# A change to a kernel

A Trainium2 kernel in raw Bass. Each change is traced through the code before it is run; then its result is given, and at the end why.

## The inputs

The reference program's inputs, by name, type and shape:

~~~text
x: float32 [2, 256, 128]
ctx_1024: float32 [2, 512, 128]
L0_attn_w_qkv: float32 [16, 3, 128, 64]
L0_attn_w_o: float32 [1024, 128]
L0_xattn_sim_alpha: float32 [1]
L0_xattn_sim_beta: float32 [1]
L0_ffn_W1: float32 [8, 128, 512]
L0_ffn_b1: float32 [8, 512]
L0_ffn_W2: float32 [8, 512, 128]
L0_ffn_b2: float32 [8, 128]
L0_ffn_Wr: float32 [128, 8]
L0_ffn_br: float32 [8]
~~~

## The kernel

This version passes the check below. Parts that the changes do not touch are left out, as marked.

~~~python
from contextlib import ExitStack
import concourse.bass as bass
from concourse import mybir
F32 = mybir.dt.float32
F32R = mybir.dt.float32r
U32 = mybir.dt.uint32
ALU = mybir.AluOpType
ACT = mybir.ActivationFunctionType
AX_X = mybir.AxisListType.X
P = 128
EPS = 1e-5
def decoder_layer(nc, x, ctx, w_qkv, w_o, sim_alpha, sim_beta, W1, b1, W2, b2, Wr, br, out):
    B, S, D = x.shape
    H, _, _, N = w_qkv.shape
    K = ctx.shape[1]
    E, _, HID = W1.shape
    T = B * S
    TT = T // P
    QT = S // P
    KT = K // P
    PAIRS = H // 2
    STEPS = B * PAIRS
    UNITS = 2 * STEPS
    HC = HID // P
    CH = E * HC
    NE = B * E
    BIASED = 1
    NQK, NP, NPT, NHID, NW, NS = 3, 4, 4, 8, 4, 3
    SCALE = float(N) ** -0.5
    assert D == P and N == 64 and S == 256 and B == 2 and K == 512 and HID == 512 and HC == 4
    with ExitStack() as stack:
        def sb(name, shape, dt=F32):
            return stack.enter_context(nc.sbuf_tensor(name, shape, dt))
        def sem(name):
            return stack.enter_context(nc.semaphore(name))
        ident = sb("ident", [P, P])
# ... lines 37 to 39 left out
        xr = sb("xr", [P, TT, D])
        ctx_sb = sb("ctx_sb", [P, B * KT, D])
        ctxT = sb("ctxT", [P, B, K])
        wqkv = sb("wqkv", [P, 3, H * N])
        wo = sb("wo", [P, PAIRS, D])
        ab = sb("ab", [P, 2])
        nab = sb("nab", [P, 4])
# ... lines 47 to 58 left out
        rstd = sb("rstd", [P, 3, TT])
        xn = sb("xn", [P, TT, D])
        xaT = sb("xaT", [P, T])
        xnT = sb("xnT", [P, T])
        xThi = sb("xThi", [P, T], F32R)
# ... lines 64 to 97 left out
        wgtT = sb("wgtT", [E, T])
        hid = sb("hid", [P, NHID, 2, S])
        bank = [stack.enter_context(nc.psum_tensor(f"bank{n}", [P, 512], F32)) for n in range(8)]
        bank_scores, bank_turned = bank[0:3], bank[3:5]
        bank_proj, bank_o, bank_m = bank[5:8]
        bank_hidden = [bank[2], bank[0], bank[1], bank[3]]
        bank_expert = [bank_proj, bank_o]
        ONE_TURNED = 20
        bank_x = bank_turned[1]
        bank_cross = [bank_m, bank_x]
        def proj_bank(s):
            return bank_turned[1] if s == 1 else bank_proj
        def turned(u):
            return bank_turned[u % 2 if u < ONE_TURNED else 0]
        def norm_bank(m):
            return bank_x if NORMS[m][0] == 2 else bank_m
        ld_ctx, ld_wo, ld_ab, ld_small, ld_b1 = (sem(n) for n in ("ld_ctx", "ld_wo", "ld_ab", "ld_small", "ld_b1"))
        ld_x = [sem(f"ld_x{b}") for b in range(B)]
        ld_w = [sem(f"ld_w{n}") for n in range(8)]
        ld_w1 = [sem(f"ld_w1_{n}") for n in range(E)]
        ld_w2 = [sem(f"ld_w2_{n}") for n in range(E)]
        stored = sem("stored")
        identity_ready = sem("identity_ready")
        zeroed = sem("zeroed")
# ... lines 122 to 131 left out
        xT_psum = sem("xT_psum")
        xaT_ready = sem("xaT_ready")
        ctxT_psum = sem("ctxT_psum")
        ctxT_ready = sem("ctxT_ready")
        b1T_psum = sem("b1T_psum")
        b1_ready = sem("b1_ready")
        x2nT_ready = sem("x2nT_ready")
        x3nT_ready = sem("x3nT_ready")
        x3_split = sem("x3_split")
        v_psum = sem("v_psum")
        v_ready = sem("v_ready")
        proj_psum = sem("proj_psum")
        qk_ready = sem("qk_ready")
        scores_ready = sem("scores_ready")
        max_ready = sem("max_ready")
        exp_ready = sem("exp_ready")
        rden_ready = sem("rden_ready")
        probs_ready = sem("probs_ready")
        pT_psum = sem("pT_psum")
        pT_ready = sem("pT_ready")
# ... lines 152 to 166 left out
        xout_psum = sem("xout_psum")
        x2_ready = sem("x2_ready")
        logit_psum = sem("logit_psum")
        shift_ready = sem("shift_ready")
# ... lines 171 to 177 left out
        h_ready = sem("h_ready")
        eo_psum = sem("eo_psum")
        summed = sem("summed")
        x_t = x.rearrange("b (t p) d -> p (b t) d", p=P)
        out_t = out.rearrange("b (t p) d -> p (b t) d", p=P)
        HALF = H * N // 2
        QUART = HALF // 2
        WPIECES = [(0, 0, QUART), (1, 0, QUART), (2, 0, HALF), (0, QUART, QUART), (1, QUART, QUART),
                   (2, HALF, HALF), (0, HALF, HALF), (1, HALF, HALF)]
        QPIECES = [n for n, piece in enumerate(WPIECES) if piece[0] == 0]
        VPIECES = [(0, 0), (1, 0), (0, 1), (1, 1), (2, 0), (3, 0), (2, 1), (3, 1)]
        NORMS = [(0, 0), (0, 1), (1, 0), (2, 0), (1, 1), (2, 1)]
        block = stack.enter_context(nc.Block())
        @block.sync
        def _(sp):
            def piece(n):
                a, first, count = WPIECES[n]
                sp.dma_start(wqkv[:, a, first:first + count].rearrange("p (h n) -> p h n", n=N),
                             w_qkv[first // N:(first + count) // N, a].rearrange("h d n -> d h n")).then_inc(ld_w[n], 16)
            def first_layer(e):
                if e >= NW:
                    sp.wait_ge(elo_ready, e - NW + 1)
                sp.dma_start(w1raw[:, e % NW], W1[e]).then_inc(ld_w1[e], 16)
            sp.dma_start(xr[:, 0:QT], x_t[:, 0:QT]).then_inc(ld_x[0], 16)
            for n in range(len(WPIECES)):
                piece(n)
            first_layer(0)
            sp.dma_start(ctx_sb[:, :, :], ctx.rearrange("b (c p) d -> p (b c) d", p=P)).then_inc(ld_ctx, 16)
            for e in range(1, NW):
                first_layer(e)
            sp.dma_start(b1r[:, :], b1.rearrange("e (c p) -> (e c) p", p=P)).then_inc(ld_b1, 16)
            sp.dma_start(wo[:, :, :], w_o.rearrange("(c p) d -> p c d", p=P)).then_inc(ld_wo, 16)
            sp.dma_start(ab[:, 0:1], sim_alpha.partition_broadcast(P)).then_inc(ld_ab, 16)
            sp.dma_start(ab[:, 1:2], sim_beta.partition_broadcast(P)).then_inc(ld_ab, 16)
            sp.dma_start(b2s[:, :], b2).then_inc(ld_small, 16)
            sp.dma_start(wr[:, :], Wr).then_inc(ld_small, 16)
            sp.dma_start(brb[:, :], br.partition_broadcast(P)).then_inc(ld_small, 16)
            for e in range(NW, E):
                first_layer(e)
            for e in range(E):
                sp.dma_start(w2[:, e], W2[e].rearrange("(c p) d -> p c d", p=P)).then_inc(ld_w2[e], 16)
            for t in range(TT):
                sp.wait_ge(summed, QT * (E * (t // QT + 1) - 1) + t % QT + 1)
                sp.dma_start(out_t[:, t], xr[:, t]).then_inc(stored, 16)
            sp.wait_ge(stored, 16 * TT)
        @block.gpsimd
        def _(pool):
            def scale_queries(m):
                n = QPIECES[m]
                _, first, count = WPIECES[n]
                pool.wait_ge(ld_w[n], 16)
                nc.gpsimd.tensor_scalar(wqkv[:, 0, first:first + count], wqkv[:, 0, first:first + count], SCALE, 1.0,
                                        ALU.mult, ALU.mult).then_inc(wq_scaled, 1)
            def split_hi(e):
                pool.wait_ge(ld_w1[e], 16)
                nc.gpsimd.tensor_copy(w1hi[:, e], w1raw[:, e % NW]).then_inc(ehi_ready, 1)
            def split_lo(e):
                pool.wait_ge(ehi_ready, e + 1)
                nc.gpsimd.tensor_tensor(w1lo[:, e], w1raw[:, e % NW], w1hi[:, e].bitcast(F32), ALU.subtract)\
                    .then_inc(elo_ready, 1)
            def root(m):
                n, b = NORMS[m]
                pool.wait_ge(var_ready, m + 1)
                nc.gpsimd.tensor_tensor(rstd[:, n, b * QT:(b + 1) * QT], vare[:, n, b * QT:(b + 1) * QT],
                                        half[:, :], ALU.pow).then_inc(rstd_ready, 1)
            def normalise(u):
                pool.wait_ge(rden_ready, u + 1)
                for t in range(QT):
                    last = nc.gpsimd.tensor_scalar(probs[:, u % NP, t], probs[:, u % NP, t], rden[:, u, t:t + 1], 1.0,
                                                   ALU.mult, ALU.mult)
                last.then_inc(probs_ready, 1)
            def offset_exponential(t):
                pool.wait_ge(expn_ready, t + 1)
                nc.gpsimd.tensor_scalar(expn[:, t % QT], expn[:, t % QT], -1.0, -1.0, ALU.mult, ALU.add)\
                    .then_inc(offset_ready, 1)
            def sigmoid(q):
                b, c2 = q // 2, q % 2
                pool.wait_ge(tanh_ready, q + 1)
                half_rows = thT[:, 2 * c2:2 * c2 + 2].rearrange("p c s -> p (c s)")
                nc.gpsimd.tensor_scalar(half_rows, half_rows, 0.5, 0.5, ALU.mult, ALU.add).then_inc(sim_ready, 1)
            def one_hot(t):
                pool.wait_ge(index_ready, t + 1)
                if t >= QT:
                    pool.wait_ge(agg_psum, 2)
                if t == 0:
                    pool.wait_ge(iota_ready, 1)
                nc.gpsimd.tensor_scalar(mask[:, t % QT], iota_k[:, :], idxf[:, t:t + 1], None, ALU.is_equal)\
                    .then_inc(mask_ready, 1)
            nc.gpsimd.memset(ident[:, :], 0.0).then_inc(zeroed, 1)
            nc.gpsimd.memset(half[:, :], -0.5).then_inc(const_ready, 1)
            nc.gpsimd.memset(ones[:, :], 1.0).then_inc(const_ready, 1)
            pool.wait_ge(zeroed, 1)
            nc.gpsimd.affine_select(out=ident[:, :], in_=ident[:, :], compare_op=ALU.not_equal, fill=1.0,
                                    base=0, pattern=[[-1, P]], channel_multiplier=1).then_inc(identity_ready, 1)
            pool.wait_ge(const_ready, 2)
# ... lines 273 to 276 left out
            nc.gpsimd.iota(iota_k[:, :], [[1, K]], base=0, channel_multiplier=0,
                           allow_small_or_imprecise_dtypes=True).then_inc(iota_ready, 1)
            scale_queries(2)
            for i in range(STEPS):
# ... lines 281 to 308 left out
        @block.scalar
        def _(act):
            act.dma_start(xr[:, QT:TT], x_t[:, QT:TT]).then_inc(ld_x[1], 16)
            def copy_xaT(b):
                act.wait_ge(xT_psum, b + 1)
                nc.scalar.activation(xaT[:, b * S:(b + 1) * S], bank_m[:, 0:S], ACT.Copy).then_inc(xaT_ready, 1)
            def copy_v(n):
                act.wait_ge(v_psum, n + 1)
                t, h2 = VPIECES[n]
                nc.scalar.activation(v[:, t, h2 * HALF:(h2 + 1) * HALF], bank_m[:, 0:HALF], ACT.Copy).then_inc(v_ready, 1)
            def exponentials(u):
                act.wait_ge(max_ready, u + 1)
                if u >= NP:
                    act.wait_ge(pT_psum, u - NP + 1)
                for t in range(QT):
                    last = nc.scalar.activation(probs[:, u % NP, t], bank_scores[u % NS][:, t * S:(t + 1) * S], ACT.Exp,
                                                bias=nmax[:, u, t:t + 1], accum_out=den[:, u, t:t + 1])
                last.then_inc(exp_ready, 1)
            def copy_turned(u):
                act.wait_ge(pT_psum, u + 1)
                if u >= NPT:
                    act.wait_ge(av_done, (u - NPT) // 2 + 1)
                nc.scalar.activation(probsT[:, u % NPT].rearrange("p c s -> p (c s)"), turned(u)[:, :],
                                     ACT.Copy).then_inc(pT_ready, 1)
            def copy_x2nT(b):
                act.wait_ge(xT_psum, (3, 5)[b])
                nc.scalar.activation(xnT[:, b * S:(b + 1) * S], bank_m[:, 0:S], ACT.Copy).then_inc(x2nT_ready, 1)
            def sim_exponential(t):
                act.wait_ge(const_ready, 3)
                act.wait_ge(sim_psum, t + 1)
                if t >= QT:
                    act.wait_ge(mask_ready, t - QT + 1)
                nc.scalar.activation(expn[:, t % QT], bank_cross[t % QT][:, :], ACT.Exp, scale=nab[:, 0:1],
                                     bias=nab[:, 1:2]).then_inc(expn_ready, 1)
            def simT_tanh(q):
                b, c2 = q // 2, q % 2
                act.wait_ge(simT_psum, q + 1)
                if b:
                    act.wait_ge(xout_psum, b)
                nc.scalar.activation(thT[:, 2 * c2:2 * c2 + 2].rearrange("p c s -> p (c s)"), bank_cross[c2][:, :], ACT.Tanh,
                                     scale=nab[:, 2:3], bias=nab[:, 3:4]).then_inc(tanh_ready, 1)
            def copy_x3nT(b):
                act.wait_ge(xT_psum, (4, 6)[b])
                nc.scalar.activation(xnT[:, b * S:(b + 1) * S], bank_x[:, 0:S], ACT.Copy).then_inc(x3nT_ready, 1)
            def router_tanh(b):
                act.wait_ge(shift_ready, b + 1)
                nc.scalar.activation(lth[:, b * QT:(b + 1) * QT], lsh[:, b * QT:(b + 1) * QT], ACT.Tanh, scale=0.5)\
                    .then_inc(lth_ready, 1)
            def gelu(p):
                if p == 0:
                    act.wait_ge(b1_ready, 1)
                act.wait_ge(h_psum, p + 1)
                if p >= NHID:
                    act.wait_ge(eo_psum, (p - NHID) // 2 + 1)
                for i in range(2):
                    c = 2 * (p % (2 * E)) + i
                    last = nc.scalar.activation(hid[:, p % NHID, i], bank_hidden[p % 4][:, i * S:(i + 1) * S], ACT.Gelu,
                                                bias=b1s[:, c:c + 1])
                last.then_inc(h_ready, 1)
            copy_xaT(0)
            for i in range(STEPS + 1):
                if i == 11:
                    copy_x2nT(0)
                if i == 12:
                    simT_tanh(0)
                if i < STEPS:
                    exponentials(2 * i)
                if i == 0:
                    copy_v(0)
                if i == 1:
                    copy_xaT(1)
                    copy_v(1)
                if i == 11:
                    sim_exponential(0)
                    sim_exponential(1)
                if i == 12:
                    simT_tanh(1)
                if i >= 1:
                    copy_turned(2 * i - 2)
                if i == 16:
# ... lines 389 to 393 left out
                if i == 15:
                    copy_x3nT(0)
            for n in range(NE):
                if n == 2:
                    copy_x2nT(1)
                if n == 3:
                    sim_exponential(2)
                    sim_exponential(3)
                gelu(2 * n)
                if n == 7:
                    router_tanh(1)
                gelu(2 * n + 1)
                if n == 3:
                    simT_tanh(2)
                    simT_tanh(3)
                if n == 6:
                    copy_x3nT(1)
        @block.tensor
        def _(pe):
            def turn_tiles(m, src):
                b = NORMS[m][1]
                if m == 1:
                    pe.wait_ge(v_ready, 1)
                if NORMS[m][0] == 2:
                    pe.wait_ge(outk_ready, 2 * b + 2)
                for g in range(QT):
                    pe.wait_ge(norm_ready, m * QT + g + 1)
                    last = nc.tensor.transpose(norm_bank(m)[:, g * P:(g + 1) * P], src[:, b * QT + g], ident[:, :])
                last.then_inc(xT_psum, 1)
            def project_v(n):
                t, h2 = VPIECES[n]
                pe.wait_ge(xaT_ready, 1 if n == 0 else 2)
                if h2 == 0:
                    pe.wait_ge(ld_w[2], 16)
                else:
                    pe.wait_ge(ld_w[5], 16)
                if n >= 1:
                    pe.wait_ge(v_ready, n)
                if n == 6:
                    pe.wait_ge(ctxT_ready, 1)
                if n == 7:
                    pe.wait_ge(ctxT_ready, 2)
                nc.tensor.matmul(bank_m[:, 0:HALF], xaT[:, t * P:(t + 1) * P], wqkv[:, 2, h2 * HALF:(h2 + 1) * HALF],
                                 start=True, stop=True).then_inc(v_psum, 1)
            def project(s):
                b, j = s // PAIRS, s % PAIRS
                pe.wait_ge(xaT_ready, b + 1)
                if j < PAIRS // 4:
                    pe.wait_ge(wq_scaled, 1)
                    pe.wait_ge(ld_w[1], 16)
                elif j < PAIRS // 2:
                    pe.wait_ge(wq_scaled, 2)
                    pe.wait_ge(ld_w[4], 16)
                else:
                    pe.wait_ge(wq_scaled, 3)
                    pe.wait_ge(ld_w[7], 16)
                if s >= 2:
                    pe.wait_ge(qk_ready, s)
                for a in range(2):
                    last = nc.tensor.matmul(proj_bank(s)[:, a * S:(a + 1) * S], wqkv[:, a, j * P:(j + 1) * P],
                                            xaT[:, b * S:(b + 1) * S], start=True, stop=True)
                last.then_inc(proj_psum, 1)
            def scores(s):
                pe.wait_ge(qk_ready, s + 1)
                if s >= 1:
                    pe.wait_ge(exp_ready, 2 * s - 1)
                for t in range(QT):
                    for hh in range(2):
                        u, r = 2 * s + hh, slice(hh * N, (hh + 1) * N)
                        last = nc.tensor.matmul(bank_scores[u % NS][:, t * S:(t + 1) * S], qk[r, s % NQK, t * P:(t + 1) * P],
                                                qk[r, s % NQK, S:2 * S], start=True, stop=True)
                        if t == QT - 1:
                            last.then_inc(scores_ready, 1)
            def turn(u):
                pe.wait_ge(probs_ready, u + 1)
                if u == 1:
                    pe.wait_ge(qk_ready, 2)
                if u > ONE_TURNED:
                    pe.wait_ge(pT_ready, u)
                elif u >= 2:
                    pe.wait_ge(pT_ready, u - 1)
                for c in range(QT):
                    for t in range(QT):
                        last = nc.tensor.transpose(turned(u)[:, c * S + t * P:c * S + (t + 1) * P],
                                                   probs[:, u % NP, t, c * P:(c + 1) * P], ident[:, :])
                last.then_inc(pT_psum, 1)
            def attend(s):
                b, j = s // PAIRS, s % PAIRS
                pe.wait_ge(pT_ready, 2 * s + 2)
                pe.wait_ge(v_ready, 4 * b + (2 if j < PAIRS // 2 else 4))
                if s >= 1:
                    pe.wait_ge(oT_ready, s)
                for c in range(QT):
                    for hh in range(2):
                        h = 2 * j + hh
                        last = nc.tensor.matmul(bank_o[hh * N:(hh + 1) * N, 0:S], v[:, b * QT + c, h * N:(h + 1) * N],
                                                probsT[:, (2 * s + hh) % NPT, c], start=(c == 0), stop=(c == QT - 1))
                last.then_inc(av_done, 1)
            def project_out(b, first, count):
                if first == 0:
                    if b == 0:
                        pe.wait_ge(b1_ready, 1)
                        pe.wait_ge(ld_wo, 16)
                    else:
                        pe.wait_ge(x2_ready, b)
                for j in range(first, first + count):
                    s = b * PAIRS + j
                    pe.wait_ge(oT_ready, s + 1)
                    for g in range(QT):
                        last = nc.tensor.matmul(bank_m[:, g * P:(g + 1) * P], oT[:, s, g * P:(g + 1) * P], wo[:, j],
                                                start=(j == 0 and g == 0), stop=(j == PAIRS - 1), skip_group_check=True)
                if first + count == PAIRS:
                    last.then_inc(out_done, 1)
            def turn_context(b):
                pe.wait_ge(ld_ctx, 16)
                pe.wait_ge(v_ready, 6 + b)
                for c in range(KT):
                    last = nc.tensor.transpose(bank_m[:, c * P:(c + 1) * P], ctx_sb[:, b * KT + c], ident[:, :])
                last.then_inc(ctxT_psum, 1)
            def turn_b1():
                pe.wait_ge(ld_b1, 16)
                pe.wait_ge(v_ready, 8)
                nc.tensor.transpose(bank_m[:, 0:CH], b1r[:, :], ident[0:CH, 0:CH]).then_inc(b1T_psum, 1)
            def similarity(t):
                pe.wait_ge(x2nT_ready, t // QT + 1)
                if t == 1:
                    pe.wait_ge(pT_ready, ONE_TURNED)
                if t == TT - 1:
                    pe.wait_ge(bias_ready, 1)
                nc.tensor.matmul(bank_cross[t % QT][:, :], xnT[:, t * P:(t + 1) * P], ctxT[:, t // QT], start=True, stop=True)\
                    .then_inc(sim_psum, 1)
            def similarity_turned(q):
                b, c2 = q // 2, q % 2
                pe.wait_ge(expn_ready, q + 1)
                for i in range(2):
                    c = 2 * c2 + i
                    last = nc.tensor.matmul(bank_cross[c2][:, i * S:(i + 1) * S], ctxT[:, b, c * P:(c + 1) * P],
                                            xnT[:, b * S:(b + 1) * S], start=True, stop=True)
                last.then_inc(simT_psum, 1)
            def aggregate(b):
                pe.wait_ge(xm_ready, QT * (b + 1))
                pe.wait_ge(mask_ready, QT * (b + 1))
                for c in range(KT):
# ... lines 537 to 539 left out
                    for g in range(QT):
                        m = mask[:, g, c * P:(c + 1) * P]
                        nc.tensor.matmul(bank_cross[c2][:, at:at + D + 2], m, xmhi[:, g], start=(g == 0), stop=False)
                        last = nc.tensor.matmul(bank_cross[c2][:, at:at + D], m, xmlo[:, g], start=False, stop=(g == QT - 1))
                    if i == 1:
                        last.then_inc(agg_psum, 1)
            def cross_out(b):
                for c in range(KT):
                    pe.wait_ge(outk_ready, 2 * b + c // 2 + 1)
                    pe.wait_ge(sim_ready, 2 * b + c // 2 + 1)
                    for g in range(QT):
                        last = nc.tensor.matmul(bank_m[:, g * P:(g + 1) * P], thT[:, c, g * P:(g + 1) * P], outk[:, c],
                                                start=(c == 0 and g == 0), stop=(c == KT - 1), skip_group_check=True)
                last.then_inc(xout_psum, 1)
            def logits(b):
                pe.wait_ge(x3nT_ready, b + 1)
                pe.wait_ge(ld_small, 48)
                for g in range(QT):
                    t = b * QT + g
                    last = nc.tensor.matmul(bank_x[:, g * E:(g + 1) * E], xnT[:, t * P:(t + 1) * P], wr[:, :],
                                            start=True, stop=True)
                last.then_inc(logit_psum, 1)
            def turn_weights(b):
                pe.wait_ge(wgt_ready, b + 1)
                for g in range(QT):
                    last = nc.tensor.transpose(bank_x[0:E, g * P:(g + 1) * P], wgt[:, b * QT + g], ident[:, :])
                last.then_inc(wgtT_psum, 1)
            def biases(b):
                pe.wait_ge(wgtT_ready, b + 1)
                for g in range(QT):
                    t = b * QT + g
                    last = nc.tensor.matmul(bank_x[:, g * P:(g + 1) * P], wgtT[:, t * P:(t + 1) * P], b2s[:, :],
                                            start=True, stop=True)
                last.then_inc(bias_psum, 1)
            def hidden(p):
# ... lines 575 to 577 left out
                if p < 3:
                    pe.wait_ge(exp_ready, UNITS - 2 + p)
                elif p == 3:
                    pe.wait_ge(pT_ready, UNITS)
                else:
                    pe.wait_ge(h_ready, p - 3)
                if b == 0:
                    pe.wait_ge(elo_ready, e + 1)
                tok = slice(b * S, (b + 1) * S)
                for i in range(2):
                    cols = slice((p % 2 * 2 + i) * P, (p % 2 * 2 + i + 1) * P)
                    dst = bank_hidden[p % 4][:, i * S:(i + 1) * S]
                    nc.tensor.matmul(dst, w1hi[:, e, cols], xThi[:, tok], start=True, stop=False)
                    nc.tensor.matmul(dst, w1hi[:, e, cols], xTlo[:, tok], start=False, stop=False)
                    last = nc.tensor.matmul(dst, w1lo[:, e, cols], xThi[:, tok], start=False, stop=True)
                last.then_inc(h_psum, 1)
            def expert_out(n):
                b, e = n // E, n % E
                pe.wait_ge(h_ready, 2 * n + 2)
                if b == 0:
                    pe.wait_ge(ld_w2[e], 16)
                if n == 0:
                    pe.wait_ge(qk_ready, STEPS)
                elif n == 1:
                    pe.wait_ge(oT_ready, STEPS)
                else:
                    pe.wait_ge(summed, QT * (n - 1))
                for g in range(QT):
                    for c in range(HC):
                        last = nc.tensor.matmul(bank_expert[n % 2][:, g * P:(g + 1) * P],
                                                hid[:, (2 * n + c // 2) % NHID, c % 2, g * P:(g + 1) * P], w2[:, e, c],
                                                start=(c == 0), stop=(c == HC - 1))
                last.then_inc(eo_psum, 1)
            pe.wait_ge(identity_ready, 1)
            turn_tiles(0, xn)
            project(0)
            project(1)
            for i in range(STEPS):
                scores(i)
                if i == 14:
                    aggregate(0)
                if i >= 2:
                    attend(i - 2)
                if i == 11:
                    similarity(0)
                    similarity(1)
                if i == 12:
                    similarity_turned(1)
                if i >= 1:
                    turn(2 * i - 2)
                if i == 0:
                    project_v(0)
                    turn_tiles(1, xn)
                if 1 <= i < 8:
                    project_v(i)
                if i == 8:
                    project_out(0, 0, 3)
                if i + 2 < STEPS:
                    project(i + 2)
                if i == 9:
                    project_out(0, 7, 1)
                if i >= 1:
                    turn(2 * i - 1)
                if i == 5:
                    turn_context(0)
                if i == 6:
                    turn_context(1)
                if i == 7:
                    turn_b1()
                if i == 8:
                    project_out(0, 3, 4)
                if i == 10:
                    turn_tiles(2, xn)
                if i == 11:
                    similarity_turned(0)
                if i == 14:
                    cross_out(0)
                if i == 15:
                    turn_tiles(3, xn)
            project_out(1, 0, 6)
            attend(STEPS - 2)
            logits(0)
            turn(UNITS - 2)
            hidden(0)
            turn(UNITS - 1)
            hidden(1)
            project_out(1, 6, 1)
            attend(STEPS - 1)
            hidden(2)
            project_out(1, 7, 1)
            hidden(3)
            for n in range(NE):
                if n == 0:
                    turn_weights(0)
# ... lines 672 to 675 left out
                expert_out(n)
                if n + 2 < NE:
                    hidden(2 * n + 4)
                if n == 0:
                    turn_tiles(4, xn)
                if n == 4:
                    cross_out(1)
                if n == 5:
                    turn_tiles(5, xn)
                if n + 2 < NE:
                    hidden(2 * n + 5)
                if n == 2:
# ... lines 688 to 698 left out
        def _(dve):
            steps = [0]
            step_of = {}
            def done(ins):
                steps[0] += 1
                ins.then_inc(step_done, 1)
                return steps[0]
            def after(step):
                dve.wait_ge(step_done, step)
            def layernorm_stats(m, src):
                n, b = NORMS[m]
                for t in range(b * QT, (b + 1) * QT):
                    s = done(nc.vector.bn_stats(stats[:, n, t], src[:, t]))
                after(s)
                for t in range(b * QT, (b + 1) * QT):
                    s = done(nc.vector.bn_aggr(mv[:, n, t], stats[:, n, t]))
                after(s)
                nc.vector.tensor_scalar(vare[:, n, b * QT:(b + 1) * QT], mv[:, n, b * QT:(b + 1) * QT, 1], EPS, None,
                                        ALU.add).then_inc(var_ready, 1)
            def layernorm_apply(m, src, dst):
                n, b = NORMS[m]
                dve.wait_ge(rstd_ready, m + 1)
                for t in range(b * QT, (b + 1) * QT):
                    nc.vector.tensor_scalar(dst[:, t], src[:, t], mv[:, n, t, 0:1], rstd[:, n, t:t + 1],
                                            ALU.subtract, ALU.mult).then_inc(norm_ready, 1)
            def copy_qk(s):
                dve.wait_ge(proj_psum, s + 1)
                if s >= NQK:
                    dve.wait_ge(scores_ready, 2 * (s - NQK) + 2)
                nc.vector.tensor_copy(qk[:, s % NQK], proj_bank(s)[:, :]).then_inc(qk_ready, 1)
            def copy_v(n):
                dve.wait_ge(v_psum, n + 1)
                t, h2 = VPIECES[n]
                nc.vector.tensor_copy(v[:, t, h2 * HALF:(h2 + 1) * HALF], bank_m[:, 0:HALF]).then_inc(v_ready, 1)
            def row_max(u):
                dve.wait_ge(scores_ready, u + 1)
                nc.vector.tensor_reduce(nmax[:, u], bank_scores[u % NS].rearrange("p (t s) -> p t s", s=S), AX_X, ALU.max,
                                        negate=True).then_inc(max_ready, 1)
            def reciprocal(u):
                dve.wait_ge(exp_ready, u + 1)
                nc.vector.reciprocal(rden[:, u], den[:, u]).then_inc(rden_ready, 1)
            def copy_o(s):
                dve.wait_ge(av_done, s + 1)
                nc.vector.tensor_copy(oT[:, s], bank_o[:, 0:S]).then_inc(oT_ready, 1)
            def residual(b):
                dve.wait_ge(out_done, b + 1)
                g = slice(b * QT, (b + 1) * QT)
                nc.vector.tensor_tensor(xr[:, g], bank_m[:, 0:S].rearrange("p (t d) -> p t d", d=D), xr[:, g],
                                        ALU.add).then_inc(x1_ready, 1)
                dve.wait_ge(x1_ready, b + 1)
                layernorm_stats(2 + 2 * b, xr)
            def add_normalised(b):
                m = 2 + 2 * b
                g = slice(b * QT, (b + 1) * QT)
                dve.wait_ge(norm_ready, QT * (m + 1))
                step_of["normalised added", b] = done(nc.vector.tensor_tensor(xr[:, g], xr[:, g], xn[:, g], ALU.add))
            def largest(t):
                dve.wait_ge(offset_ready, t + 1)
                step_of["largest", t] = done(nc.vector.max(top8[:, t], expn[:, t % QT]))
            def choose(t):
                after(step_of["largest", t])
                s = done(nc.vector.max_index(idx8[:, t], top8[:, t], expn[:, t % QT]))
                step_of["similarity", t] = done(nc.vector.reciprocal(smax[:, t:t + 1], top8[:, t, 0:1]))
                after(s)
                nc.vector.tensor_copy(idxf[:, t:t + 1], idx8[:, t, 0:1]).then_inc(index_ready, 1)
            def weight_token(t):
                g = t % QT
                after(step_of["similarity", t])
                if t >= QT:
                    dve.wait_ge(agg_psum, 2)
                s = done(nc.vector.tensor_scalar(xm[:, g], xn[:, t], smax[:, t:t + 1], -1.0, ALU.mult, ALU.mult))
                after(s)
                after(done(nc.vector.tensor_copy(xmhi[:, g, 0:D], xm[:, g])))
                nc.vector.tensor_tensor(xmlo[:, g], xm[:, g], xmhi[:, g, 0:D].bitcast(F32), ALU.subtract).then_inc(xm_ready, 1)
# ... lines 773 to 786 left out
            def cross_residual(b):
                g = slice(b * QT, (b + 1) * QT)
                dve.wait_ge(xout_psum, b + 1)
                after(step_of["normalised added", b])
                nc.vector.tensor_tensor(xr[:, g], bank_m[:, 0:S].rearrange("p (t d) -> p t d", d=D), xr[:, g],
                                        ALU.add).then_inc(x2_ready, 1)
                dve.wait_ge(x2_ready, b + 1)
                layernorm_stats(3 + 2 * b, xr)
            def split_x3(b):
                tok = slice(b * S, (b + 1) * S)
                dve.wait_ge(x3nT_ready, b + 1)
                after(done(nc.vector.tensor_copy(xThi[:, tok], xnT[:, tok])))
                nc.vector.tensor_tensor(xTlo[:, tok], xnT[:, tok], xThi[:, tok].bitcast(F32), ALU.subtract)\
                    .then_inc(x3_split, 1)
# ... lines 801 to 826 left out
            def copy_wgtT(b):
                dve.wait_ge(wgtT_psum, b + 1)
                nc.vector.tensor_copy(wgtT[:, b * S:(b + 1) * S], bank_x[0:E, 0:S]).then_inc(wgtT_ready, 1)
            def scale_and_offset():
                dve.wait_ge(ld_ab, 32)
                nc.vector.tensor_scalar(nab[:, 0:2], ab[:, :], -1.0, None, ALU.mult)
                nc.vector.tensor_scalar(nab[:, 2:4], ab[:, :], 0.5, None, ALU.mult).then_inc(const_ready, 1)
            def copy_context(b):
                dve.wait_ge(ctxT_psum, b + 1)
                nc.vector.tensor_copy(ctxT[:, b], bank_m[:, :]).then_inc(ctxT_ready, 1)
            def copy_b1():
                dve.wait_ge(b1T_psum, 1)
                nc.vector.tensor_copy(b1s[:, :], bank_m[:, 0:CH]).then_inc(b1_ready, 1)
            def add_biases(b, n):
                dve.wait_ge(bias_psum, b + 1)
                if n:
                    dve.wait_ge(summed, QT * n)
                g = slice(b * QT, (b + 1) * QT)
                nc.vector.tensor_tensor(xr[:, g], bank_x[:, 0:S].rearrange("p (t d) -> p t d", d=D), xr[:, g],
                                        ALU.add).then_inc(bias_ready, 1)
            def weight_expert(n):
                b, e = n // E, n % E
                dve.wait_ge(eo_psum, n + 1)
                if e == 0:
                    dve.wait_ge(wgt_ready, b + 1)
                    dve.wait_ge(x2_ready, b + 1)
                if e == BIASED:
                    dve.wait_ge(bias_ready, b + 1)
                for g in range(QT):
                    t = b * QT + g
                    if e:
                        dve.wait_ge(summed, QT * (n - 1) + g + 1)
                    nc.vector.scalar_tensor_tensor(out=xr[:, t], in0=bank_expert[n % 2][:, g * P:(g + 1) * P],
                                                   scalar=wgt[:, t, e:e + 1], in1=xr[:, t], op0=ALU.mult, op1=ALU.add)\
                        .then_inc(summed, 1)
            dve.wait_ge(ld_x[0], 16)
            layernorm_stats(0, xr)
            layernorm_apply(0, xr, xn)
            dve.wait_ge(ld_x[1], 16)
            layernorm_stats(1, xr)
            copy_qk(0)
            copy_qk(1)
            layernorm_apply(1, xr, xn)
            dve.wait_ge(const_ready, 2)
            nc.vector.tensor_copy(xmhi[:, :, D:D + 2], ones[:, :].unsqueeze(1).to_broadcast([P, QT, 2])).then_inc(ones_ready, 1)
            for i in range(STEPS + 2):
                if i == 6:
                    copy_context(0)
                if i == 7:
                    copy_context(1)
                if i == 8:
                    copy_b1()
                    scale_and_offset()
                if i == 15:
                    cross_residual(0)
                if i == 16:
                    split_x3(0)
                if i < STEPS:
                    row_max(2 * i)
                    row_max(2 * i + 1)
                if i == 10:
                    layernorm_apply(2, xr, xn)
                if i == 13:
                    weight_token(1)
                if i == 14:
                    context_rows(0)
                if i == 15:
                    layernorm_apply(3, xr, xn)
                if i == 17:
                    router_weights(0)
                if 0 <= i - 2 < STEPS:
                    copy_o(i - 2)
                if i == 16:
                    router_shift(0)
                if i == 11:
                    add_normalised(0)
                if i < STEPS:
                    reciprocal(2 * i)
                if i == 12:
                    largest(1)
                    choose(1)
                if 2 <= i < 8:
                    copy_v(i)
                if i + 2 < STEPS:
                    copy_qk(i + 2)
                if i == 12:
                    weight_token(0)
                if i < STEPS:
                    reciprocal(2 * i + 1)
                if i == 9:
                    residual(0)
                if i == 11:
                    largest(0)
                    choose(0)
            residual(1)
            copy_wgtT(0)
            layernorm_apply(4, xr, xn)
            for n in range(NE):
                weight_expert(n)
                if n == 0:
# ... lines 927 to 938 left out
                if n == 4:
                    cross_residual(1)
                    layernorm_apply(5, xr, xn)
                if n == 5:
                    split_x3(1)
# ... lines 944 to 951 left out
_INS = ["x", "ctx_1024", "L0_attn_w_qkv", "L0_attn_w_o", "L0_xattn_sim_alpha", "L0_xattn_sim_beta",
        "L0_ffn_W1", "L0_ffn_b1", "L0_ffn_W2", "L0_ffn_b2", "L0_ffn_Wr", "L0_ffn_br"]
def kernel(**inputs):
# ... lines 955 to 959 left out
    for name in _INS:
        a = np.ascontiguousarray(inputs[name])
        arrays[name] = a
        args.append(nc.dram_tensor(name, a.shape, mybir.dt.from_np(a.dtype), kind="ExternalInput").ap())
    out = nc.dram_tensor("out", inputs["x"].shape, F32, kind="ExternalOutput").ap()
    decoder_layer(nc, *args, out)
    r = run_bass_kernel_spmd(nc, [arrays], core_ids=[0])
    return r.results[0]["out"]
~~~

## The check

Each version is built for the chip and then run in the instruction-level simulator with its race detector on. The run must end, and the outputs must be finite and agree with the reference within bounds. A version can fail by a data race, a semaphore race, a deadlock, NaN or inf, wrong values, a read of memory that it has not written, or a refusal by the build. The simulator fills memory that was never written with NaN and refuses most reads of bytes that still belong to an earlier tile.

## Change 1, to the kernel above

~~~diff
--- before.py
+++ after.py
@@ -105,10 +105,14 @@
         ONE_TURNED = 20
         bank_x = bank_turned[1]
         bank_cross = [bank_m, bank_x]
+        def v_bank(n):
+            return bank_o if n in (1, 3) else bank_m
         def proj_bank(s):
             return bank_turned[1] if s == 1 else bank_proj
         def turned(u):
             return bank_turned[u % 2 if u < ONE_TURNED else 0]
+        def expert_bank(n, g):
+            return bank_m if (n, g) == (NE - 1, 1) else bank_expert[n % 2]
         def norm_bank(m):
             return bank_x if NORMS[m][0] == 2 else bank_m
         ld_ctx, ld_wo, ld_ab, ld_small, ld_b1 = (sem(n) for n in ("ld_ctx", "ld_wo", "ld_ab", "ld_small", "ld_b1"))
@@ -139,7 +143,8 @@
         x3nT_ready = sem("x3nT_ready")
         x3_split = sem("x3_split")
         v_psum = sem("v_psum")
-        v_ready = sem("v_ready")
+        v_first = sem("v_first")
+        v_rest = sem("v_rest")
         proj_psum = sem("proj_psum")
         qk_ready = sem("qk_ready")
         scores_ready = sem("scores_ready")
@@ -315,7 +320,7 @@
             def copy_v(n):
                 act.wait_ge(v_psum, n + 1)
                 t, h2 = VPIECES[n]
-                nc.scalar.activation(v[:, t, h2 * HALF:(h2 + 1) * HALF], bank_m[:, 0:HALF], ACT.Copy).then_inc(v_ready, 1)
+                nc.scalar.activation(v[:, t, h2 * HALF:(h2 + 1) * HALF], v_bank(n)[:, 0:HALF], ACT.Copy).then_inc(v_first, 1)
             def exponentials(u):
                 act.wait_ge(max_ready, u + 1)
                 if u >= NP:
@@ -366,7 +371,10 @@
                                                 bias=b1s[:, c:c + 1])
                 last.then_inc(h_ready, 1)
             copy_xaT(0)
+            copy_v(0)
             for i in range(STEPS + 1):
+                if i == 2:
+                    copy_xaT(1)
                 if i == 11:
                     copy_x2nT(0)
                 if i == 12:
@@ -374,9 +382,6 @@
                 if i < STEPS:
                     exponentials(2 * i)
                 if i == 0:
-                    copy_v(0)
-                if i == 1:
-                    copy_xaT(1)
                     copy_v(1)
                 if i == 11:
                     sim_exponential(0)
@@ -400,9 +405,9 @@
                     sim_exponential(2)
                     sim_exponential(3)
                 gelu(2 * n)
-                if n == 7:
+                gelu(2 * n + 1)
+                if n == 8:
                     router_tanh(1)
-                gelu(2 * n + 1)
                 if n == 3:
                     simT_tanh(2)
                     simT_tanh(3)
@@ -410,10 +415,18 @@
                     copy_x3nT(1)
         @block.tensor
         def _(pe):
+            def keep_busy(count):
+                for _ in range(count):
+                    nc.tensor.matmul(bank_o[:, 0:P], ident[:, :], ident[:, :], start=True, stop=True)
+            def values_copied(n):
+                if n < 2:
+                    pe.wait_ge(v_first, n + 1)
+                else:
+                    pe.wait_ge(v_rest, n - 1)
             def turn_tiles(m, src):
                 b = NORMS[m][1]
                 if m == 1:
-                    pe.wait_ge(v_ready, 1)
+                    values_copied(2)
                 if NORMS[m][0] == 2:
                     pe.wait_ge(outk_ready, 2 * b + 2)
                 for g in range(QT):
@@ -422,18 +435,16 @@
                 last.then_inc(xT_psum, 1)
             def project_v(n):
                 t, h2 = VPIECES[n]
-                pe.wait_ge(xaT_ready, 1 if n == 0 else 2)
+                pe.wait_ge(xaT_ready, 1 if n < 4 else 2)
                 if h2 == 0:
                     pe.wait_ge(ld_w[2], 16)
                 else:
                     pe.wait_ge(ld_w[5], 16)
-                if n >= 1:
-                    pe.wait_ge(v_ready, n)
-                if n == 6:
-                    pe.wait_ge(ctxT_ready, 1)
-                if n == 7:
-                    pe.wait_ge(ctxT_ready, 2)
-                nc.tensor.matmul(bank_m[:, 0:HALF], xaT[:, t * P:(t + 1) * P], wqkv[:, 2, h2 * HALF:(h2 + 1) * HALF],
+                if n in (2, 3):
+                    values_copied(n - 2)
+                elif n > 4:
+                    values_copied(n - 1)
+                nc.tensor.matmul(v_bank(n)[:, 0:HALF], xaT[:, t * P:(t + 1) * P], wqkv[:, 2, h2 * HALF:(h2 + 1) * HALF],
                                  start=True, stop=True).then_inc(v_psum, 1)
             def project(s):
                 b, j = s // PAIRS, s % PAIRS
@@ -480,7 +491,8 @@
             def attend(s):
                 b, j = s // PAIRS, s % PAIRS
                 pe.wait_ge(pT_ready, 2 * s + 2)
-                pe.wait_ge(v_ready, 4 * b + (2 if j < PAIRS // 2 else 4))
+                values_copied(1)
+                values_copied(4 * b + (1 if j < PAIRS // 2 else 3) if s else 3)
                 if s >= 1:
                     pe.wait_ge(oT_ready, s)
                 for c in range(QT):
@@ -492,7 +504,7 @@
             def project_out(b, first, count):
                 if first == 0:
                     if b == 0:
-                        pe.wait_ge(b1_ready, 1)
+                        pe.wait_ge(ctxT_ready, 2)
                         pe.wait_ge(ld_wo, 16)
                     else:
                         pe.wait_ge(x2_ready, b)
@@ -506,13 +518,16 @@
                     last.then_inc(out_done, 1)
             def turn_context(b):
                 pe.wait_ge(ld_ctx, 16)
-                pe.wait_ge(v_ready, 6 + b)
+                if b == 0:
+                    values_copied(7)
+                else:
+                    pe.wait_ge(b1_ready, 1)
                 for c in range(KT):
                     last = nc.tensor.transpose(bank_m[:, c * P:(c + 1) * P], ctx_sb[:, b * KT + c], ident[:, :])
                 last.then_inc(ctxT_psum, 1)
             def turn_b1():
                 pe.wait_ge(ld_b1, 16)
-                pe.wait_ge(v_ready, 8)
+                pe.wait_ge(ctxT_ready, 1)
                 nc.tensor.transpose(bank_m[:, 0:CH], b1r[:, :], ident[0:CH, 0:CH]).then_inc(b1T_psum, 1)
             def similarity(t):
                 pe.wait_ge(x2nT_ready, t // QT + 1)
@@ -602,15 +617,21 @@
                     pe.wait_ge(oT_ready, STEPS)
                 else:
                     pe.wait_ge(summed, QT * (n - 1))
+                if n == NE - 1:
+                    pe.wait_ge(x2_ready, B)
                 for g in range(QT):
                     for c in range(HC):
-                        last = nc.tensor.matmul(bank_expert[n % 2][:, g * P:(g + 1) * P],
+                        last = nc.tensor.matmul(expert_bank(n, g)[:, g * P:(g + 1) * P],
                                                 hid[:, (2 * n + c // 2) % NHID, c % 2, g * P:(g + 1) * P], w2[:, e, c],
                                                 start=(c == 0), stop=(c == HC - 1))
-                last.then_inc(eo_psum, 1)
+                    if n == NE - 1 or g == QT - 1:
+                        last.then_inc(eo_psum, 1)
             pe.wait_ge(identity_ready, 1)
+            keep_busy(10)
             turn_tiles(0, xn)
+            keep_busy(1)
             project(0)
+            project_v(0)
             project(1)
             for i in range(STEPS):
                 scores(i)
@@ -626,23 +647,32 @@
                 if i >= 1:
                     turn(2 * i - 2)
                 if i == 0:
-                    project_v(0)
-                    turn_tiles(1, xn)
-                if 1 <= i < 8:
-                    project_v(i)
+                    project_v(1)
+                if i == 1:
+                    project_v(3)
+                if 2 <= i < 6:
+                    project_v(i + 2)
+                if i == 6:
+                    turn_context(0)
+                if i == 7:
+                    turn_context(1)
                 if i == 8:
                     project_out(0, 0, 3)
                 if i + 2 < STEPS:
                     project(i + 2)
+                if i == 0:
+                    project_v(2)
                 if i == 9:
                     project_out(0, 7, 1)
+                if i == 14:
+                    cross_out(0)
+                if i == 15:
+                    project_out(1, 0, 3)
                 if i >= 1:
                     turn(2 * i - 1)
-                if i == 5:
-                    turn_context(0)
+                if i == 1:
+                    turn_tiles(1, xn)
                 if i == 6:
-                    turn_context(1)
-                if i == 7:
                     turn_b1()
                 if i == 8:
                     project_out(0, 3, 4)
@@ -650,11 +680,9 @@
                     turn_tiles(2, xn)
                 if i == 11:
                     similarity_turned(0)
-                if i == 14:
-                    cross_out(0)
                 if i == 15:
                     turn_tiles(3, xn)
-            project_out(1, 0, 6)
+            project_out(1, 3, 3)
             attend(STEPS - 2)
             logits(0)
             turn(UNITS - 2)
@@ -729,7 +757,7 @@
             def copy_v(n):
                 dve.wait_ge(v_psum, n + 1)
                 t, h2 = VPIECES[n]
-                nc.vector.tensor_copy(v[:, t, h2 * HALF:(h2 + 1) * HALF], bank_m[:, 0:HALF]).then_inc(v_ready, 1)
+                nc.vector.tensor_copy(v[:, t, h2 * HALF:(h2 + 1) * HALF], v_bank(n)[:, 0:HALF]).then_inc(v_rest, 1)
             def row_max(u):
                 dve.wait_ge(scores_ready, u + 1)
                 nc.vector.tensor_reduce(nmax[:, u], bank_scores[u % NS].rearrange("p (t s) -> p t s", s=S), AX_X, ALU.max,
@@ -846,7 +874,6 @@
                                         ALU.add).then_inc(bias_ready, 1)
             def weight_expert(n):
                 b, e = n // E, n % E
-                dve.wait_ge(eo_psum, n + 1)
                 if e == 0:
                     dve.wait_ge(wgt_ready, b + 1)
                     dve.wait_ge(x2_ready, b + 1)
@@ -854,9 +881,11 @@
                     dve.wait_ge(bias_ready, b + 1)
                 for g in range(QT):
                     t = b * QT + g
+                    if n == NE - 1 or g == 0:
+                        dve.wait_ge(eo_psum, n + g + 1)
                     if e:
                         dve.wait_ge(summed, QT * (n - 1) + g + 1)
-                    nc.vector.scalar_tensor_tensor(out=xr[:, t], in0=bank_expert[n % 2][:, g * P:(g + 1) * P],
+                    nc.vector.scalar_tensor_tensor(out=xr[:, t], in0=expert_bank(n, g)[:, g * P:(g + 1) * P],
                                                    scalar=wgt[:, t, e:e + 1], in1=xr[:, t], op0=ALU.mult, op1=ALU.add)\
                         .then_inc(summed, 1)
             dve.wait_ge(ld_x[0], 16)
@@ -870,11 +899,7 @@
             dve.wait_ge(const_ready, 2)
             nc.vector.tensor_copy(xmhi[:, :, D:D + 2], ones[:, :].unsqueeze(1).to_broadcast([P, QT, 2])).then_inc(ones_ready, 1)
             for i in range(STEPS + 2):
-                if i == 6:
-                    copy_context(0)
                 if i == 7:
-                    copy_context(1)
-                if i == 8:
                     copy_b1()
                     scale_and_offset()
                 if i == 15:
@@ -905,10 +930,16 @@
                 if i == 12:
                     largest(1)
                     choose(1)
-                if 2 <= i < 8:
-                    copy_v(i)
+                if i == 1:
+                    copy_v(3)
+                if 2 <= i < 6:
+                    copy_v(i + 2)
+                if i in (6, 7):
+                    copy_context(i - 6)
                 if i + 2 < STEPS:
                     copy_qk(i + 2)
+                if i == 0:
+                    copy_v(2)
                 if i == 12:
                     weight_token(0)
                 if i < STEPS:
~~~

### Trace

1. Hunks in order.
 - `v_bank(n)`: pieces 1 and 3 of V go to `bank_o`, the rest to `bank_m`. `expert_bank(n, g)`: only (NE-1, 1) goes to `bank_m`.
 - `v_ready` becomes `v_first` (ACT) and `v_rest` (DVE).
 - ACT: `copy_v(0)` before the loop, `copy_v(1)` at i=0, `copy_xaT(1)` at i=2, `router_tanh(1)` after `gelu(17)` (n=8).
 - PE: `keep_busy` writes `bank_o`; `values_copied`; new waits in `turn_tiles(1)`, `project_v`, `attend`, `project_out`, `turn_context`, `turn_b1`.
 - PE: `expert_out` gains an `x2_ready` wait and a second `eo_psum` increment at n=NE-1.
 - PE loop: `project_v`, `turn_tiles(1)`, the context turns, `turn_b1`, `cross_out(0)` and `project_out(1,0,3)` move.
 - DVE: `copy_v(2..7)` incs `v_rest`; `copy_context` and `copy_b1` move; the `eo_psum` wait goes inside the g loop.

2. Sizes. `project_out(0, 7, 1)` ends a group on `first + count == PAIRS`, so PAIRS=8, STEPS=16, H=16, HALF=512: one V piece fills a 2 KiB bank. PE's `hidden(2E)` needs x3 of batch 1, whose `turn_tiles(5)` is issued at n=5 after `hidden(14)`; so E is at least 8, and E=8 fits everything (NE=16). The n==8 branch exists.

3. V counts. PE issues pieces 0 (before the loop), 1 and 2 (i=0), 3 (i=1), then 4..7 (i=2..5), so `v_psum` n+1 names piece n. ACT copies 0, 1: `v_first` 1, 2. DVE copies 2 (i=0), 3 (i=1), 4..7 (i=2..5): `v_rest` 1..6. `values_copied(n)` waits `v_first` n+1 or `v_rest` n-1, which matches. Each semaphore has a single, in-order incrementing engine, so no count can be met by a different increment.

4. `bank_m`, first part. `turn_tiles(0)` writes, `copy_xaT(0)` reads; `project_v(0)` waits `xaT_ready` 1. Piece 2 waits `values_copied(0)`. `turn_tiles(1)` waits `values_copied(2)`, i.e. `v_rest` 1. Piece 4 has no `values_copied`: is the bank free? It waits `xaT_ready` 2, which `copy_xaT(1)` raises after reading the bank. Pieces 5, 6, 7 wait `v_rest` 3, 4, 5. Pieces 0..3 have t in {0,1}, tokens of batch 0, so `xaT_ready` 1 suffices for them.

5. `bank_m`, context. Turn order is now context 0 (i=6), b1 (i=6 end), context 1 (i=7). Context 0 waits `v_rest` 6; b1 waits `ctxT_ready` 1; context 1 waits `b1_ready` 1; `project_out(0,0,3)` waits `ctxT_ready` 2. DVE order is `copy_context(0)` at i=6, `copy_b1` at the start of i=7, `copy_context(1)` later in i=7. The same order on both sides, each reader finished before the next writer.

6. `bank_o`. `keep_busy` writes from `ident`, after `identity_ready`; fp32 SBUF operands and a PSUM output are legal. Nothing reads those values. `project_v(1)` then overwrites with `start=True`; the Trainium skill's tensor page says matmuls start and complete in program order, so this write lands last. Piece 3 waits `values_copied(1)`. `attend(0)` must not write before DVE has copied piece 3: `4 * b + (...) if s else 3` parses with the conditional outermost, so s=0 waits `v_rest` 2. That closes it.

7. Does `attend` have its data? s=1..3: pieces 0, 1 by `v_first` 2. s=4..7: `values_copied(3)`. s=8: `values_copied(5)`, `v_rest` 4, pieces 4 and 5. s=12: `values_copied(7)`. All are covered, with `values_copied(1)` waited always.

8. Early deadlock? PE i=0: `scores(0)`, piece 1, `project(2)`, piece 2. DVE i=0 holds `reciprocal(0)`, needing `exponentials(0)`, behind only `copy_v(0)` on ACT, whose piece precedes the loop on PE. PE i=1: `scores(1)`, `turn(0)`, piece 3 (needs ACT's `copy_v(1)` at i=0), `project(3)`, `turn(1)`, `turn_tiles(1)`. ACT i=2 starts with `copy_xaT(1)`, needing only that. DVE i=1 waits for `exponentials(2)`, ACT i=1, then piece 3. At i=2 piece 4 needs `copy_xaT(1)`, and `attend(0)` needs DVE i=1. No circle. At i=6, `turn_context(0)` needs `copy_v(7)` from DVE i=5; `turn(11)` before `turn_b1` needs `reciprocal(11)`, also DVE i=5.

9. `cross_out(0)` now precedes `turn(27)` at i=14. It needs `outk_ready` from DVE's `context_rows(0)` at i=14, behind `row_max(28)`, `row_max(29)`, whose scores PE issued first. `aggregate(0)` is issued earlier too. Could the pool's sigmoids sit behind something needing `turn(27)`? `exponentials(29)` waits `pT_psum` 26, turns 0..25, so even normalise(29) does not need it. The pool loop itself is left out.

10. `project_out(1,0,3)` at i=15 waits `x2_ready` 1, raised by `cross_residual(0)` at the start of DVE i=15 after its `bank_m` read. DVE i=14 needs exponentials 28 and 29, `attend(12)`: all issued before. While the partial sum stays in `bank_m`, PE runs `turn(29)` (`bank_turned[0]`), `turn_tiles(3)` (`bank_x`), `project_out(1,3,3)`. No other `first_mm` hits that bank. j=0..2 need `oT_ready` 9..11, long available. The group continues with `start` false.

11. Last expert. `expert_out(15)` waits `summed` 28, so `weight_expert(13)` has left `bank_o`; g=1 writes `bank_m`, last used by `cross_out(1)` and read by `cross_residual(1)`, which raises `x2_ready` 2 = B. `turn_tiles(5)` uses `bank_x`. `eo_psum` goes 1..15, then 16 (g=0) and 17 (g=1); DVE waits n+g+1 = 16, 17. For n<15 the wait is n+1 at g=0, and the increment comes after both g. DVE's g=0 read in `bank_o` runs beside PE's write in `bank_m`: different banks. `gelu`'s largest wait is 12, unaffected.

12. `router_tanh(1)` after `gelu(17)`. `gelu(17)` needs `hidden(17)`, issued at PE n=6, and `eo_psum` 5. `hidden(17)` needs `expert_out(6)` (`summed` 10, experts 0..4) and `gelu(13)`. DVE can block on `lth_ready` only after `split_x3(1)` at n=5, with experts 0..5 summed. `weight_expert(8)` needs `wgt_ready` 2; nothing in `hidden(16)`/`hidden(17)` does. If PE's unseen batch-1 weight turn stood before `hidden(17)` at n=6 there would be a circle, but its place is in left-out lines and printed lines do not show it.

13. Weighing. No printed line yields a fault. The riskiest new access is `attend(0)` over piece 3 in `bank_o`, closed by `values_copied(... if s else 3)`; next is `bank_m` in the last expert, closed by `pe.wait_ge(x2_ready, B)`. The remaining doubt is the unseen router placement of step 12. A pass is expected.

Verdict before the run: it passes the check (chance of passing: 88 in 100).

### Result

The version passed the check. It also gave the right result on a Trainium2 chip.

## Why change 1 passed

A near version failed with a data race:

~~~text
PsumBankConflict: PSUM bank conflict (core 0): DVE READ(bank5) and the earlier PE WRITE(bank5) both use PSUM bank 5, partitions 0-31, and nothing orders them: the earlier instruction is PE instruction #422 and engine DVE is only synchronized with PE instructions through #418.
Prior Instruction I-1399 :  PE Matmult out=[dt.float32@bank5_set+128:[[512, 128], [1, 128]]] in=[dt.float32@w2_set+384:[[4096, 128], [1, 128]], dt.float32@hid_set+896:[[4096, 128], [1, 128]]] start_tensor_calc=False stop_tensor_calc=True tile_size=(128, 128) tile_position=(0, 0)  update:S[eo_psum]++1
[cut]
~~~

From that version to this one:

~~~diff
--- before.py
+++ after.py
@@ -112,4 +112,6 @@
         def turned(u):
             return bank_turned[u % 2 if u < ONE_TURNED else 0]
+        def expert_bank(n, g):
+            return bank_m if (n, g) == (NE - 1, 1) else bank_expert[n % 2]
         def norm_bank(m):
             return bank_x if NORMS[m][0] == 2 else bank_m
@@ -363,5 +365,5 @@
                 act.wait_ge(h_psum, p + 1)
                 if p >= NHID:
-                    act.wait_ge(eo_psum, QT * ((p - NHID) // 2 + 1))
+                    act.wait_ge(eo_psum, (p - NHID) // 2 + 1)
                 for i in range(2):
                     c = 2 * (p % (2 * E)) + i
@@ -616,10 +618,13 @@
                 else:
                     pe.wait_ge(summed, QT * (n - 1))
+                if n == NE - 1:
+                    pe.wait_ge(x2_ready, B)
                 for g in range(QT):
                     for c in range(HC):
-                        last = nc.tensor.matmul(bank_expert[n % 2][:, g * P:(g + 1) * P],
+                        last = nc.tensor.matmul(expert_bank(n, g)[:, g * P:(g + 1) * P],
                                                 hid[:, (2 * n + c // 2) % NHID, c % 2, g * P:(g + 1) * P], w2[:, e, c],
                                                 start=(c == 0), stop=(c == HC - 1))
-                    last.then_inc(eo_psum, 1)
+                    if n == NE - 1 or g == QT - 1:
+                        last.then_inc(eo_psum, 1)
             pe.wait_ge(identity_ready, 1)
             keep_busy(10)
@@ -877,8 +882,9 @@
                 for g in range(QT):
                     t = b * QT + g
-                    dve.wait_ge(eo_psum, QT * n + g + 1)
+                    if n == NE - 1 or g == 0:
+                        dve.wait_ge(eo_psum, n + g + 1)
                     if e:
                         dve.wait_ge(summed, QT * (n - 1) + g + 1)
-                    nc.vector.scalar_tensor_tensor(out=xr[:, t], in0=bank_expert[n % 2][:, g * P:(g + 1) * P],
+                    nc.vector.scalar_tensor_tensor(out=xr[:, t], in0=expert_bank(n, g)[:, g * P:(g + 1) * P],
                                                    scalar=wgt[:, t, e:e + 1], in1=xr[:, t], op0=ALU.mult, op1=ALU.add)\
                         .then_inc(summed, 1)
~~~

The riskiest place is the last expert, where `weight_expert(15)` starts on half g=0 while PE still computes g=1. `return bank_m if (n, g) == (NE - 1, 1) else bank_expert[n % 2]` puts g=1 in `bank_m`, away from DVE's read in `bank_o`. `pe.wait_ge(x2_ready, B)` holds that write until `cross_residual(1)` has read `bank_m`. For every other n, `if n == NE - 1 or g == QT - 1` raises `eo_psum` only after both halves, and DVE waits for n+1.

The near version raised `eo_psum` after each half, and both halves shared one bank. The message shows it: DVE is synchronized through PE #418, while #422 writes bank5 at column 128, the g=1 half. HC=4 matmuls separate them, so DVE, likely reading g=0, knew only that g=0 was finished. The operands `w2_set+384` and `hid_set+896` give e=0, c=3, and n=0 or 8 (likely 0).

The deciding rule is in the message and in the Trainium skill's PSUM page: two engines on one bank and partition quadrant need ordering, even at disjoint columns. By that page an overlap on a chip would raise an error and can return wrong data; no chip run of the near version is shown.

The trace in hindsight. The forecast was right. Step 11 decided it: for n<15 the increment "comes after both g", and for n=15 the halves lie in "different banks". Its numbers recount: `summed` 28, `eo_psum` 16 and 17, largest `gelu` wait (31-8)//2+1 = 12.

Step 8 is false in "behind only `copy_v(0)` on ACT": `copy_xaT(0)` also stands ahead of it. Its producer, `turn_tiles(0)`, precedes the PE loop, so no circle follows.

Step 2's E=8 is confirmed by the message: the `w2_set` partition stride 4096 is E·4·128.

Steps 9 and 12 rested partly on left-out lines (the pool loop, the batch-1 weight turn). The pass settles both doubts for the simulator, and the chip run gave the right result.

To carry over. When a consumer is released after half of a PSUM result, check that the half still being written by TensorE lies in another bank (or another partition quadrant), not merely in other columns, and that the new bank's last reader is waited for.
